# A change to a kernel

A Trainium2 kernel in raw Bass. Each change is traced through the code before it is run; then its result is given, and at the end why.

## The inputs

From the reference program:

~~~python
kernel_name = 'mk_seq_postln_d2_jaxref_r4_8e2c39'
~~~

The reference program's inputs, by name, type and shape:

~~~text
L0_attn_x: float32 [4, 1024, 256]
L0_attn_Wq: float32 [256, 256]
L0_attn_Wk: float32 [256, 256]
L0_attn_Wv: float32 [256, 256]
L0_attn_Wo: float32 [256, 256]
L0_ffn_w_gate: int32 [768, 256]
L0_ffn_w_up: int32 [768, 256]
L0_ffn_w_down: int32 [256, 768]
L1_attn_Wq: float32 [256, 256]
L1_attn_Wk: float32 [256, 256]
L1_attn_Wv: float32 [256, 256]
L1_attn_Wo: float32 [256, 256]
L1_attn_lambda_q1: float32 [16]
L1_attn_lambda_k1: float32 [16]
L1_attn_lambda_q2: float32 [16]
L1_attn_lambda_k2: float32 [16]
L1_attn_ln_w: float32 [32]
L1_attn_ln_b: float32 [32]
L1_ffn_wqkv: float32 [2, 256, 1536]
L1_ffn_q_scale: float32 [2, 64]
L1_ffn_k_scale: float32 [2, 64]
L1_ffn_wo: float32 [2, 512, 256]
L1_ffn_ln_g: float32 [2, 256]
L1_ffn_ln_b: float32 [2, 256]
L1_ffn_w1: float32 [2, 256, 1364]
L1_ffn_b1: float32 [2, 1364]
L1_ffn_w2: float32 [2, 682, 256]
L1_ffn_b2: float32 [2, 256]
~~~

## The kernel

This version passes the check below. Parts that the changes do not touch are left out, as marked.

~~~python
import numpy as np
from collections import Counter
from contextlib import ExitStack
import concourse.bass as bass
from concourse import mybir
F32 = mybir.dt.float32
F32R = mybir.dt.float32r
I32 = mybir.dt.int32
ALU = mybir.AluOpType
ACT = mybir.ActivationFunctionType
AX = mybir.AxisListType
LAMBDA_INIT = 0.8 - 0.6 * float(np.exp(-0.3 * 12))
NB, S, D = 4, 1024, 256
NT = NB * S // 128
# ... lines 15 to 21 stand in the diff
        "act d_exp": 1.2, "dve d_soft": 0.2, "pe d_flip": 0.44, "act d_flip": 0.62, "pe d_rb": 0.95,
# ... lines 23 to 30 stand in the diff
       "pe d_sim1": 14.2, "dve d_max0": 10, "dve d_max1": 21.1, "act d_exp0": 15.7, "act d_exp1": 28,
       "pe d_flip0": 7.3, "pe d_flip1": 26.1, "act d_flip0": 33.8, "act d_flip1": 1.7, "dve d_soft0": 20.3,
       "dve d_soft1": 6.8, "pe d_w0": 28.7, "pe d_w1": 11.6, "pe d_rb": 38.8, "act d_rb": -13.6, "dve d_o": 26.2,
       "act d_o": 33.1, "dve d_ol": 37.8, "pe d_wo": 18.2, "dve d_wo": 38.7, "dve n_st": 61.7, "pool n_st": 28.3,
       "dve n_nm": 37.8, "d_x": -1.3}
class Plan:
    def __init__(self):
        self.steps, self.total, self.value = [], Counter(), {}
        self.slot, self.room, self.placed = {}, {}, set()
    def add(self, kind, *i, **marks):
        for eng, n in marks.items():
            self.value[eng, kind, i] = (self.total[eng], self.total[eng] + n)
            self.total[eng] += n
        self.steps.append((kind, i, frozenset(marks)))
        self.placed.add((kind, i))
    def land(self, name, n, kind, *i):
        self.total[name] += 16 * n
        self.value["dma", kind, i] = (name, self.total[name])
    def take(self, ring, kind, *i):
        self.slot[kind, i], self.room[kind, i] = ring.idle.pop(0)
# ... lines 51 to 54 left out
class Ring:
    def __init__(self, slots, *after):
        self.idle = [(s, after) for s in slots]
    def give(self, slot, *after):
        self.idle.append((slot, after))
    def drop(self, slot):
        return self.idle.pop([s for s, _ in self.idle].index(slot))
# ... lines 62 to 64 left out
    def wait_ge(self, sem, value):
        if value > self.seen.get(sem.name, 0):
            self.e.wait_ge(sem, value)
            self.seen[sem.name] = value
# ... lines 69 to 81 left out
        for _ in g:
            pass
def raw32(ap):
    return ap.bitcast(F32)
# ... lines 86 to 92 left out
def build(nc, A, out):
    with ExitStack() as ctx:
        def sem(name):
            return ctx.enter_context(nc.semaphore(name))
# ... lines 97 to 108 left out
        keep = nc.dram_tensor("keep", (128, NT, D), F32, kind="Internal").ap()
        shared = sbin(ctx, "shared", [128, 8 * S], F32R)
        tables = sbin(ctx, "tables", [128, 2 * S])
        scl = sbin(ctx, "scl", [128, 2, 2, 64])
        wqkv = shared[:, 0:6144].rearrange("p (a b n) -> p a b n", a=2, b=2)
        xpos = tables[:, :].rearrange("p (a b c) -> p a b c", a=4, b=8)
# ... lines 115 to 204 left out
        def hidden(j):
            return slice(0, HT) if j < 5 else slice(0, 62)
        weights = {}
        def weight(key, raw, hi, lo, src, scale=None, by=("act", "dve"), after=()):
# ... lines 209 to 213 left out
        P = Plan()
        slot, room = P.slot, P.room
        def weight_in(ring, name, raws, key, hi, lo, src, scale=None, by=("act", "dve"), after=()):
# ... lines 217 to 343 left out
        def plan_c():
# ... lines 345 to 425 left out
            def finish_head(n, sh):
                yield
                yield
                b, s16 = n // 4, 4 * (n % 4) + sh
                if s16 % 2:
                    P.take(bank, "c_ft", n, sh)
                    P.take(tmps, "c_odd", n, sh)
                    P.add("c_ft", n, sh, pe=1, dve=3, pool=1)
                    tmps.give(slot["c_odd", (n, sh)], ("pool", "c_ft", n, sh))
# ... lines 435 to 441 stand in the diff
                P.take(tmps, "c_n1", b, u)
                P.add("c_n1", b, u, act=1)
                yield
                P.add("c_n2", b, u, dve=1, pool=2)
# ... lines 446 to 483 stand in the diff
                    key = ("qkv", 0, j, k)
                    P.take(tmps, "w_in", key)
# ... lines 486 to 492 left out
                    for _ in range(3):
                        yield
# ... lines 495 to 501 stand in the diff
            ahead = (y for n in range(16) for y in maxima(n))
            def lead(count_of):
# ... lines 504 to 552 left out
            for k, later in enumerate(weigh()):
# ... lines 554 to 562 left out
                    back.insert(0, rotated(b + 1))
                advance(back if later else post)
# ... lines 565 to 592 stand in the diff
            tqs = Ring([0])
            over_at, engine_at, blocked, ready = {}, Counter(), {}, []
# ... lines 595 to 601 stand in the diff
                for r in refs:
                    if r not in P.value:
                        blocked.setdefault(r, []).append(o)
                if not o["left"]:
                    free(o)
# ... lines 607 to 610 left out
            def settle(refs):
                for r in refs:
                    for o in blocked.pop(r, ()):
                        o["left"] -= 1
                        if not o["left"]:
                            free(o)
# ... lines 617 to 624 left out
            def run(until):
                while ready:
                    times = [starts(o) for o in ready]
                    first = min(times)
                    if first >= until:
                        return
                    t, _, k = min((o["due"], k, k) for k, o in enumerate(ready) if times[k] <= first + EPS)
                    o, t = ready.pop(k), times[k]
                    for r, kind, *v in o["takes"]:
                        P.take(r, kind, *v)
                    ref = (o["eng"], o["kind"], o["i"])
                    engine_at[o["eng"]] = over_at[ref] = t + o["took"]
                    if o["place"]:
                        o["place"](t + o["took"])
                    else:
                        P.add(o["kind"], *o["i"], **{o["eng"]: o["n"]})
                    for r, kind, *v in o["gives"]:
                        r.give(slot[kind, tuple(v)], (o["eng"], o["kind"], *o["i"]))
                        r.idle.sort(key=room_at)
                    settle([ref])
            def fetch(due, key, hi, lo, src, after):
                def begin(t):
                    weight_in(raws, "raw_d", d_raw, key, hi, lo, src, None, ("act", "pool"), after)
# ... lines 648 to 654 stand in the diff
                op(due, "act", "w_out", (key,), after=[("sp", "w_in", key)], gives=[(room_of_raws, "raw", *key)], place=split)
            room_of_raws = Ring(range(2))
# ... lines 657 to 665 left out
            def fetch_w1(due, l, j, *after):
                ws = slice(2 * HT * j, 2 * HT * (j + 1) if j < 5 else 11 * HT + 2)
# ... lines 668 to 675 left out
            def window(l, win):
# ... lines 677 to 682 left out
                def put(eng, kind, *i, n_of=1, after=(), **rings):
                    wait = DUE[f"{eng} {kind}" + (str(i[0]) if kind in BY_HALF else "")]
                    op(due + wait, eng, kind, n + i, n_of, list(after) + behind(eng, kind, *i), **rings)
                if win % 4 == 0:
                    last = [("pe", "d_v", *ago(1))] if g else []
# ... lines 688 to 691 left out
                    for k in range(2):
# ... lines 693 to 695 left out
                        op(due + DUE["d_x"], "dve", "d_x", w4 + (k,), 1, [("act", "d_x", *w4, k)] + [("dve", "d_x", *w4, 0)] * k,
                           gives=[(bank, "d_x", *w4, k)])
                rows_split = ("dve", "d_x", *w4, 1)
                for j in range(2):
# ... lines 700 to 706 stand in the diff
                    put("act", "d_turn", j, after=[("pe", "d_turn", *n, j)] + behind("pe", "d_sim", 1, k=3) * j,
                        gives=[(bank, "d_turn", *n, j)])
# ... lines 709 to 711 left out
                put("dve", "d_scale", after=[("dve", "d_add", *n), ("pool", "d_r", *n)] + behind("pe", "d_turn", 1),
                    gives=[(tqs, "d_tq", *n)])
# ... lines 714 to 749 left out
            def ffn(l, bk):
                n, b = (l, bk), 8 * l + bk
                before = divmod(b - 1, 8)
                chain, pace = [], PERIOD * 4 * SPREAD / 19
                def put(k, eng, kind, *i, n_of=1, after=(), **rings):
                    op(PERIOD * (4 * b + 3) + LATE + pace * k, eng, kind, n + i, n_of, after, **rings)
                def product(kind, *i, after=(), **rings):
                    put(len(chain), "pe", kind, *i, after=list(after) + chain[-1:] + ([("pe", "f_down", *before, 5)] if not chain and b else []),
                        **rings)
                    chain.append(("pe", kind, *n, *i))
# ... lines 760 to 773 stand in the diff
                    if j < 5:
                        product("f_a", j, after=loaded, takes=[(bank, "f_a", *n, j)])
                    if j > 0:
                        down(j - 1)
                    def ones(t, j=j):
                        P.add("f_hp", *n, j, dve=1)
# ... lines 780 to 800 stand in the diff
                for win in range(NT):
                    window(l, win)
                for bk in range(8):
                    ffn(l, bk)
# ... lines 805 to 828 stand in the diff
                fetch_w2(1, 0, j, *done)
            run(1e8)
# ... lines 831 to 833 left out
        P.land("x0", 1, "x_in", 0)
        P.add("x_in", 0)
# ... lines 836 to 845 stand in the diff
        sems = {"pe": sem("tensor_done"), "act": sem("scalar_done"), "dve": sem("vector_done"), "pool": sem("gpsimd_done")}
        for name in sorted({v[0] for (eng, *_), v in P.value.items() if eng == "dma"}):
            sems[name] = sem("landed_" + name)
        PE, SC, VE, GP = sems["pe"], sems["act"], sems["dve"], sems["pool"]
# ... lines 850 to 856 stand in the diff
                    count[e] = P.value[e, kind, i][1]
        kinds = {kind for kind, *_ in P.steps}
        def of(eng, kind, i, part=None):
            assert kind in kinds or eng == "dma", kind
            if kind in ends:
                return sems[eng], ends[kind][eng]
# ... lines 863 to 865 left out
            lo, hi = P.value.get((eng, kind, i), (0, 0))
            return sems[eng], hi if part is None else lo + part
        def pe(kind, *i):
            return of("pe", kind, i)
        def act(kind, *i, part=None):
            return of("act", kind, i, part)
        def dve(kind, *i, part=None):
            return of("dve", kind, i, part)
        def pool(kind, *i, part=None):
            return of("pool", kind, i, part)
        def dma(kind, *i):
            return of("dma", kind, i)
        def freed(kind, *i):
            return [of(eng, k, tuple(j)) for eng, k, *j in room[kind, i]]
# ... lines 880 to 885 left out
            return dve("n_nm", "c", tile) if tile < 24 else dve("n_nm", "c4", (tile - 24) // 4)
# ... lines 887 to 892 left out
        for kind, i, marks in P.steps:
# ... lines 894 to 901 left out
        def tensor(e):
# ... lines 903 to 1202 left out
            def f_x(l, bk, k):
                p = bank_of("f_x", l, bk, k)
                w.wait_ge(*dve("n_nm", "d", l, 4 * bk + 3))
                for s in freed("f_x", l, bk, k):
                    w.wait_ge(*s)
# ... lines 1208 to 1214 stand in the diff
                                [(d_w1[:, 0, k, js], d_w1[:, 1, k, js], d_hb[:, 0, k, :], d_hb[:, 1, k, :]) for k in range(2)])
            def f_g(l, bk, j):
                c0 = 2 * HT * j
                js = slice(c0 + HT, c0 + 2 * HT) if j < 5 else slice(c0, c0 + 126)
                f_side("f_g", js, l, bk, j).then_inc(PE, 1)
            def f_a(l, bk, j):
                f_side("f_a", slice(2 * HT * j, 2 * HT * j + HT), l, bk, j).then_inc(PE, 1)
# ... lines 1222 to 1228 stand in the diff
                            w.wait_ge(*s)
                for i in range(4):
# ... lines 1231 to 1235 left out
            play("pe", dict(b_begin=b_begin, d_begin=d_begin, a_x=a_x, a_q=a_q, a_kv=a_kv, a_kt=a_kt_,
                      a_state=a_state, a_am=a_am_, a_out=a_out, a_ot=a_ot, a_at=a_at_, a_wo=a_wo_, b_x=b_x, b_g=b_g_, b_u=b_u,
                      b_down=b_down, c_x=c_x, c_val=c_val, c_rot=c_rot, c_max=c_max, c_row=c_row, c_s0=c_s0, c_s=c_s, c_w=c_w,
                      c_ft=c_ft, c_ot=c_ot, c_wo=c_wo, d_x=d_x, d_v=d_v_, d_qk=d_qk, d_turn=d_turn, d_sim=d_sim,
# ... lines 1240 to 1244 left out
        def scalar(e):
            w = Once(e)
            def b_begin():
# ... lines 1248 to 1389 left out
            def d_rb(l, win):
# ... lines 1391 to 1393 left out
                w.wait_ge(*pe("d_rb", l, win))
                e.activation(d_of[:, :], bank_of("d_rb", l, win), ACT.Copy).then_inc(SC, 1)
            def d_o(l, win):
                n = 32 * l + win
                if n:
# ... lines 1399 to 1404 stand in the diff
                w.wait_ge(*dma("d_const"))
                if n:
                    w.wait_ge(*dve("f_mul", *divmod((n - 1) // 6, 8), (n - 1) % 6))
                w.wait_ge(*pe("f_g", l, bk, j))
                e.activation(d_ge[m, :], bank_of("f_g", l, bk, j)[g, :], ACT.Gelu,
                             bias=d_b1[g, l, 6 + j:7 + j]).then_inc(SC, 1)
# ... lines 1411 to 1417 stand in the diff
                for eng in ("pe", "act", "pool"):
                    w.wait_ge(*of(eng, "b_begin", ()))
# ... lines 1420 to 1423 left out
            def d_begin():
# ... lines 1425 to 1428 left out
            def w_out(key):
                v, hi, lo, src, scale, by, after = weights[key]
# ... lines 1431 to 1436 left out
            def n_st(stage, *i):
                st = st_of(stage, *i)
                if stage == "d":
                    l, win = i
                    if win % 8 == 0:
                        w.wait_ge(*dve("d_hs", l, win))
                    w.wait_ge(*dma("d_hs", l, win))
                    srcs = [[x[:, win, 0:128], d_hs[slot["d_hs", (l, win)]][:, :]]]
# ... lines 1445 to 1451 stand in the diff
                n = 0
                for t, src in enumerate(srcs):
# ... lines 1454 to 1459 left out
            def n_nm(stage, *i):
# ... lines 1461 to 1638 left out
                e.tensor_tensor(at[:, 1, :], bank_of("c_ot", b, q)[:, 0:256], raw32(at[:, 0, :]), ALU.subtract).then_inc(VE, 1)
# ... lines 1640 to 1642 left out
                e.tensor_tensor(x[:, tile, :], x[:, tile, :], bank_of("c_wo", b, q)[:, 0:256], ALU.add).then_inc(VE, 1)
# ... lines 1644 to 1655 left out
            def d_ss_(l, win):
# ... lines 1657 to 1659 left out
                w.wait_ge(*act("d_qk", l, win, 1))
                e.tensor_reduce(st[:, 0, :], d_tq[:, 1, :, :].rearrange("p j (h d) -> p (j h) d", h=8), AX.X, ALU.add).then_inc(VE, 1)
            def d_rope(l, win, j):
                p3 = bank_of("d_qk", l, win, j).rearrange("p (h d) -> p h d", h=8)
# ... lines 1664 to 1670 stand in the diff
                e.tensor_tensor(m1[:, :, 0:32], p3[:, :, 32:64], sn[:, :, 0:32], ALU.mult).then_inc(VE, 1)
                e.tensor_tensor(m1[:, :, 32:64], p3[:, :, 0:32], sn[:, :, 32:64], ALU.mult).then_inc(VE, 1)
# ... lines 1673 to 1720 left out
                e.tensor_tensor(x[:, win, :], x[:, win, :], bank_of("d_wo", l, win)[:, 0:256], ALU.add).then_inc(VE, 1)
            def d_hs_(l, win):
                if win % 8 == 0:
                    e.memset(d_hs[slot["d_hs", (l, win)]][0:1, :], 0.0).then_inc(VE, 1)
            def f_x(l, bk, k):
                w.wait_ge(*dma("d_const"))
                for s in freed("f_hx", l, bk, k):
                    w.wait_ge(*s)
# ... lines 1729 to 1734 stand in the diff
                    w.wait_ge(*s)
                w.wait_ge(*act("f_ge", l, bk, j))
# ... lines 1737 to 1739 left out
                e.scalar_tensor_tensor(d_hf[slot["f_hf", (l, bk, j)]][m, :], p[m, :],
                                       d_b1[m, l, j:j + 1], d_ge[m, :], ALU.add, ALU.mult).then_inc(VE, 1)
            def f_hp(l, bk, j):
                if j == 5:
                    hp = d_hp[slot["f_hp", (l, bk, j)]]
                    for s in freed("f_hp", l, bk, j):
                        w.wait_ge(*s)
                    e.memset(raw32(hp[32:64, 0, :]), 1.0)
# ... lines 1748 to 1753 stand in the diff
                    e.tensor_tensor(x[:, tile, :], x[:, tile, :],
                                    bank_of("f_acc", l, bk, j // 2)[:, 256 * (j % 2):256 * (j % 2) + 256],
                                    ALU.add).then_inc(VE, 1)
            play("dve", dict(b_begin=b_begin, c_begin=c_begin, d_begin=d_begin, ident=ident_, w_out=w_out, n_st=n_st, n_nm=n_nm, a_x=a_x,
                      a_q=a_q, a_kv=a_kv, a_state=a_state, a_mask=a_mask, a_ot=a_ot, a_at=a_at_, a_wo=a_wo_, b_x=b_x, b_u=b_u,
# ... lines 1759 to 1765 stand in the diff
                for eng in ("pe", "act", "dve"):
                    w.wait_ge(*of(eng, "b_begin", ()))
# ... lines 1768 to 1771 left out
            def d_begin():
                for eng in ("pe", "act", "dve"):
                    w.wait_ge(*of(eng, "d_begin", ()))
            def w_out(key):
                v, hi, lo, src, scale, by, after = weights[key]
# ... lines 1777 to 1849 left out
            def c_n2(b, u):
# ... lines 1851 to 1856 left out
            def c_n3(b, u):
                if (b, u) != (3, 3):
                    o4 = c_oo[b % 2][:, :, 64 * u:64 * u + 64].rearrange("p t (h c) -> p t h c", h=2)
                    wb, bb = [v[:, :].unsqueeze(1).unsqueeze(1).broadcast_to([128, 4, 2, 32]) for v in (c_lnw, c_lnb)]
                    r3 = c_rm[u % 2][:, 2, :].rearrange("p (t h) -> p t h", t=8).unsqueeze(3).broadcast_to([128, 8, 2, 32])
                    w.wait_ge(*pool("c_n2", b, u))
                    e.tensor_tensor(o4, o4, r3, ALU.mult).then_inc(GP, 1)
                    w.wait_ge(*pool("c_n3", b, u, part=1))
                    e.tensor_tensor(o4[:, 0:4], o4[:, 0:4], wb, ALU.mult).then_inc(GP, 1)
                    w.wait_ge(*pool("c_n3", b, u, part=2))
                    e.tensor_tensor(o4[:, 0:4], o4[:, 0:4], bb, ALU.add).then_inc(GP, 1)
# ... lines 1868 to 1881 stand in the diff
                w.wait_ge(*dve("d_ss", l, win))
                e.tensor_tensor(st[:, 1, :], st[:, 0, :], half[:, :], ALU.pow).then_inc(GP, 1)
                w.wait_ge(*pool("d_r", l, win, part=1))
                e.tensor_scalar(st[:, 2, 8:16], st[:, 1, 8:16], 1e12, None, ALU.min).then_inc(GP, 1)
                e.tensor_scalar(st[:, 2, 0:8], st[:, 1, 0:8], 1e12, -8.0, ALU.min, ALU.mult).then_inc(GP, 1)
            def f_x(l, bk, k):
                hf = d_hf[slot["f_hx", (l, bk, k)]]
                if bk or l:
                    w.wait_ge(*pe("f_g", *divmod(8 * l + bk - 1, 8), 5))
                w.wait_ge(*dve("f_x", l, bk, k))
                e.tensor_copy(d_hb[:, 0, k, :], hf[:, :]).then_inc(GP, 1)
                w.wait_ge(*pool("f_x", l, bk, k, part=1))
                e.tensor_tensor(d_hb[:, 1, k, :], hf[:, :], raw32(d_hb[:, 0, k, :]), ALU.subtract).then_inc(GP, 1)
            def f_hp(l, bk, j):
                m, hp, hf = hidden(j), d_hp[slot["f_hp", (l, bk, j)]], d_hf[slot["f_hf", (l, bk, j)]]
                for s in freed("f_hp", l, bk, j):
                    w.wait_ge(*s)
                w.wait_ge(*dve("f_mul", l, bk, j))
                e.tensor_copy(hp[m, 0, :], hf[m, :]).then_inc(GP, 1)
# ... lines 1901 to 1909 stand in the diff
                      d_r=d_r, f_x=f_x, f_hp=f_hp, f_r3=f_r3))
        def sync(e):
            w = Once(e)
            def b_begin():
                for eng in ("pe", "act", "dve", "pool"):
                    w.wait_ge(*of(eng, "b_begin", ()))
# ... lines 1916 to 1923 left out
            def d_begin():
# ... lines 1925 to 1932 left out
                landed = sems[P.value["dma", "w_in", (key,)][0]]
# ... lines 1934 to 1967 left out
            def c_row(n, sh):
                i, r, landed = n % 2, 64 * (sh % 2) + 48, sems[f"row{n % 2}{sh}"]
# ... lines 1970 to 1972 left out
                w.wait_ge(*dve("c_row", n, sh))
# ... lines 1974 to 1985 stand in the diff
                e.dma_start(keep[:, 4 * i:4 * i + 4, :], x[:, 4 * i:4 * i + 4, :]).then_inc(sems[f"x{i}"], 16)
            def d_const():
                e.dma_start(d_mask[:, :, :], A["c_masks"]).then_inc(sems["consts"], 16)
                e.dma_start(d_b1[:, :, :], A["L1_ffn_b1"].rearrange("l p n -> p l n")).then_inc(sems["consts"], 16)
                for l in range(2):
                    e.dma_start(d_lg[:, l], A["L1_ffn_ln"][l]).then_inc(sems["consts"], 16)
            def d_hs_(l, win):
                s = slot["d_hs", (l, win)]
                hs, landed = d_hs[s], sems[f"hs{s}"]
                for t in freed("d_hs", l, win):
                    w.wait_ge(*t)
                w.wait_ge(*dve("d_wo", l, win))
# ... lines 1998 to 2004 stand in the diff
                else:
                    for j in range(6):
                        w.wait_ge(*pool("w_out", ("w2", 1, j, 0)))
                    w.wait_ge(*pool("w_out", ("w1", 1, 5)))
                    for k in range(2):
                        w.wait_ge(*pool("w_out", ("o", 1, k)))
                e.dma_start(d_r3[:, :, :], keep[:, 4 * bk:4 * bk + 4, :]).then_inc(sems["r3"], 16)
            def store(i):
                w.wait_ge(*dve("n_nm", "f", i))
# ... lines 2014 to 2020 stand in the diff
        @block.tensor
        def _(e):
            tensor(e)
        @block.scalar
        def _(e):
            scalar(e)
        @block.vector
        def _(e):
            vector(e)
        @block.gpsimd
        def _(e):
            gpsimd(e)
        @block.sync
        def _(e):
# ... lines 2035 to 2045 left out
    hi = np.arange(0, 64, 2, dtype=f4)
# ... lines 2047 to 2078 left out
    w1 = np.zeros((2, 256, 11 * HT + 2), np.float32)
# ... lines 2080 to 2109 left out
~~~

## The check

Each version is built for the chip and then run in the instruction-level simulator with its race detector on. The run must end, and the outputs must be finite and agree with the reference within bounds. A version can fail by a data race, a semaphore race, a deadlock, NaN or inf, wrong values, a read of memory that it has not written, or a refusal by the build. The simulator fills memory that was never written with NaN and refuses most reads of bytes that still belong to an earlier tile. The race detector takes semaphore waits and drains, with what follows from them, as order. Queue order serves between TensorE's matmuls and transposes, except in the row-tile case below; on another engine it does not order a compute instruction's write after an earlier compute instruction's read, whatever the distance. It also counts as data races, when nothing orders them, two engines on one PSUM bank and 32-partition quadrant, reads included; two matmuls from different row tiles of one tiling mode into one bank and quadrant; and two Pool instructions in which different Q7 cores both read or both write the same 16 partitions, the cores being counted from each operand's start partition. A wait on an engine's compute instruction covers its earlier compute instructions. Most reads of SBUF or PSUM bytes last written under another tensor's name are refused, padding included.

## Change 1, to the kernel above

~~~diff
--- before.py
+++ after.py
@@ -15,7 +15,7 @@
 HT = 124
 LEAD = 32
 TURN = (0, 2, 1, 3)
-PERIOD, LATE, SPREAD, AHEAD, EPS, LAG = 22.3, 67.7, 1.34, 10, 0.14, 0.05
+PERIOD, LATE, SPREAD, EPS, LAG = 22.3, 67.7, 1.34, 0.14, 0.05
 TOOK = {"pe d_x": 0.44, "act d_x": 0.62, "dve d_x": 0.72, "dve d_xs": 0.1, "pe d_qk": 1.5, "act d_qk": 0.62,
         "pe d_v": 1.5, "act d_v": 0.62, "dve d_ss": 1.25, "pool d_r": 3.7, "dve d_rope": 1.6, "dve d_add": 1.45,
         "dve d_scale": 0.72, "pe d_turn": 0.44, "act d_turn": 0.62, "pe d_sim": 0.92, "dve d_max": 1.12,
@@ -23,8 +23,11 @@
         "act d_rb": 0.62, "pe d_w": 1, "dve d_o": 0.72, "act d_o": 0.66, "dve d_ol": 0.72, "pe d_wo": 1.45,
         "dve d_wo": 0.46, "dve n_st": 0.7, "pool n_st": 0.95, "dve n_nm": 0.55, "pe f_x": 0.44, "dve f_x": 0.72,
         "pool f_x": 2.55, "pe f_g": 1.5, "pe f_a": 1.5, "act f_ge": 0.66, "dve f_mul": 0.72, "pool f_hp": 2.55,
-        "pe f_down": 1.53, "dve f_add": 1.75, "pool f_r3": 5, "sp w_in": 2.6, "act w_out": 2.2, "sp d_tabs": 3,
-        "pool d_scl": 6}
+        "pe f_down": 1.53, "dve f_add": 1.75, "pool f_r3": 2.6, "sp w_in": 2.6, "act w_out": 0.65, "pool w_out": 1.3,
+        "sp d_tabs": 5, "pool d_scl": 4.5, "sp r3_in": 3.5, "dve n_st f": 2.4, "pool n_st f": 1.4, "dve n_nm f": 1.9,
+        "act f_x": 0.62, "dve f_xl": 0.72, "dve f_hl": 0.72, "act f_hp": 0.62, "dve f_hp": 0.72, "act c_n1": 0.62, "dve c_n2": 0.7, "pool c_n2": 3.3,
+        "dve c_n3": 2.6, "pe c_ot": 0.25, "act c_ot": 0.38, "dve c_ot": 0.42, "pe c_wo": 0.74, "dve c_wo": 0.42,
+        "dve n_st c4": 2.4, "pool n_st c4": 1.4, "dve n_nm c4": 1.9, "sp keep": 0.1}
 BY_HALF = ("d_sim", "d_max", "d_exp", "d_flip", "d_soft", "d_w")
 DUE = {"pe d_qk": 14.6, "act d_qk": 4.9, "dve d_rope": 9.9, "pe d_turn": 4.9, "act d_turn": -9, "dve d_ss": 26.5,
        "pool d_r": 14.7, "dve d_add": -6, "dve d_scale": 2.1, "pe d_v": 15.5, "act d_v": 22.6, "pe d_sim0": 21.9,
@@ -435,7 +438,7 @@
                     bank.give(slot["c_ft", (n, sh)], ("dve", "c_ft", n, sh))
                 else:
                     P.use(bank, "dve", "c_ft", n, sh, pe=1, dve=2)
-                if s16 % 4 == 3:
+                if s16 % 4 == 3 and (b, s16) != (3, 15):
                     post.append(normalise(b, s16 // 4))
                 yield
             def normalise(b, u):
@@ -446,38 +449,30 @@
                 tmps.give(slot["c_n1", (b, u)], ("dve", "c_n2", b, u))
                 for _ in range(3):
                     yield
-                P.add("c_n3", b, u, **({"dve": 5} if (b, u) == (3, 3) else {"pool": 5}))
+                P.add("c_n3", b, u, pool=5)
                 normed.add((b, u))
                 yield
-            def project(b, q, group=None):
+            def project(b, q):
                 while any((b, u) not in normed for u in range(4)):
                     yield
                 tile = 8 * b + q
                 P.use(bank, "dve", "c_ot", b, q, pe=1, act=1, dve=1)
                 yield
-                if group is not None:
-                    yield
                 P.use(bank, "dve", "c_wo", b, q, pe=1, dve=1)
-                if group is None:
-                    yield
-                    P.add("n_st", "c", tile, dve=2, pool=2)
-                    yield
-                    yield
-                    P.add("n_nm", "c", tile, dve=1)
-                    done_tiles.add(tile)
-                else:
-                    group.append(tile)
-                    if len(group) % 4 == 0:
-                        P.add("n_st", "c4", len(group) // 4 - 1, dve=8, pool=2)
-                        yield
-                        P.add("n_nm", "c4", len(group) // 4 - 1, dve=4)
+                yield
+                P.add("n_st", "c", tile, dve=2, pool=2)
+                yield
+                yield
+                P.add("n_nm", "c", tile, dve=1)
+                done_tiles.add(tile)
                 yield
             def advance(jobs):
                 while jobs and next(jobs[0], "end") == "end":
                     jobs.pop(0)
             def prepare():
-                P.land("tabs", 1, "d_tabs", 0)
-                P.add("d_tabs", 0)
+                for k in range(2):
+                    P.land("tabs", 1, "d_tabs", 0, k)
+                    P.add("d_tabs", 0, k)
                 for i in range(6):
                     j, k = (2, 0, 1)[i // 2], i % 2
                     js = slice(512 * j, 512 * j + 512)
@@ -495,7 +490,8 @@
                     P.add("w_out", key, pool=2)
                     tmps.give(s, ("pool", "w_out", key))
                     yield
-                P.add("d_scl", 0, pool=6)
+                for k in range(2):
+                    P.add("d_scl", 0, k, pool=6)
             normed, done_tiles = set(), set()
             post = []
             back = []
@@ -565,28 +561,16 @@
                 if k % 256 == 255:
                     while back:
                         advance(back)
+            while post:
+                advance(post)
             P.add("d_begin")
-            spare = Ring(range(2, 4), *[(e, "d_begin") for e in ("pe", "act", "dve", "pool")])
-            bank.idle = list(spare.idle)
-            def tail():
-                while post:
-                    advance(post)
-                    yield
-                group, n = [], 0
-                jobs = [project(3, q, group) for q in range(8)]
-                while jobs:
-                    n += 1
-                    for g in list(jobs[:min(n, 3)]):
-                        if next(g, "end") == "end":
-                            jobs.remove(g)
-                    yield
-            return tail(), bank
+            return tmps
         def keep_rows(i):
             P.land(f"x{i}", 1, "keep", i)
             P.add("keep", i)
-        def plan_d(tail, spare):
+        def plan_d(tmps):
             over = [(e, "d_begin") for e in ("pe", "act", "dve", "pool")]
-            raws, bank, acc = Ring(range(2)), Ring((0, 1, 4, 5, 6, 7), *over), Ring([])
+            raws, bank, acc = Ring(range(2)), Ring((0, 1, 4, 5, 6, 7), *over), Ring((2, 3), *over)
             P.land("consts", 4, "d_const")
             P.add("d_const")
             hfs, hps, sms, pts, qts, sss, hss = [Ring(range(n)) for n in (2, 2, 2, 2, 2, 3, 2)]
@@ -595,7 +579,7 @@
             def room_at(item):
                 return max([over_at.get((e, k, tuple(v)), 0.0) + LAG for e, k, *v in item[1]] or [0.0])
             def op(due, eng, kind, i, n=1, after=(), takes=(), gives=(), place=None):
-                took = TOOK[f"{eng} {kind}"]
+                took = TOOK.get(f"{eng} {kind} {i[0] if i else None}") or TOOK[f"{eng} {kind}"]
                 refs = [(e, k, tuple(v)) for e, k, *v in after]
                 o = dict(due=due, eng=eng, took=took, kind=kind, i=i, n=n, refs=refs, takes=takes, gives=gives, place=place,
                          left=sum(r not in P.value for r in refs))
@@ -648,7 +632,7 @@
                 def split(t):
                     weight_out(raws, key)
                     raws.idle.sort(key=room_at)
-                    over_at["pool", "w_out", (key,)] = engine_at["pool"] = max(engine_at["pool"], t - 1.4) + 1.4
+                    over_at["pool", "w_out", (key,)] = engine_at["pool"] = max(engine_at["pool"], t + LAG) + TOOK["pool w_out"]
                     settle([("pool", "w_out", (key,))])
                 raw_free = dict(takes=[(room_of_raws, "raw", *key)])
                 op(due, "sp", "w_in", (key,), after=after, place=begin, **raw_free)
@@ -700,7 +684,7 @@
                     put("pe", "d_qk", j, after=[rows_split] + [("pool", "w_out", ("qkv", l, j, k)) for k in range(2)] +
                         [("pe", "d_qk", *n, 0)] * j, takes=[(bank, "d_qk", *n, j)] + [(tqs, "d_tq", *n)] * (1 - j))
                     put("act", "d_qk", j, after=[("pe", "d_qk", *n, j)])
-                    put("dve", "d_rope", j, n_of=3, after=[("dve", "d_ss", *n), ("act", "d_qk", *n, j)] + [("pool", "d_scl", l)] +
+                    put("dve", "d_rope", j, n_of=3, after=[("dve", "d_ss", *n), ("act", "d_qk", *n, j)] + [("pool", "d_scl", l, win % 8 // 4)] +
                         [("dve", "d_rope", *n, 0)] * j, gives=[(bank, "d_qk", *n, j)])
                     put("pe", "d_turn", j, after=[("dve", "d_scale", *n) if j else ("dve", "d_add", *n)],
                         takes=[(bank, "d_turn", *n, j)] + [(qts, "d_qt", *n)] * (1 - j))
@@ -760,14 +744,20 @@
                 for k in range(2):
                     product("f_x", k, after=[("dve", "n_nm", "d", l, 4 * bk + 3)], takes=[(bank, "f_x", *n, k)])
                     put(1, "dve", "f_x", k, after=[("pe", "f_x", *n, k)], takes=[(hfs, "f_hx", *n, k)], gives=[(bank, "f_x", *n, k)])
-                    put(1, "pool", "f_x", k, n_of=2, after=[("dve", "f_x", *n, k)] + ([("pe", "f_g", *before, 5)] if b else []),
-                        gives=[(hfs, "f_hx", *n, k)])
+                    free_rows = [("pe", "f_g", *before, 5)] if b else []
+                    if b == 15:
+                        put(1, "act", "f_x", k, after=[("dve", "f_x", *n, k)] + free_rows)
+                        put(1, "dve", "f_xl", k, after=[("act", "f_x", *n, k)], gives=[(hfs, "f_hx", *n, k)])
+                    else:
+                        put(1, "pool", "f_x", k, n_of=2, after=[("dve", "f_x", *n, k)] + free_rows, gives=[(hfs, "f_hx", *n, k)])
+                rows_split = ("dve", "f_xl", *n, 1) if b == 15 else ("pool", "f_x", *n, 1)
+                part_split = ("dve", "f_hl") if b == 15 else ("pool", "f_hp")
                 def down(j):
-                    product("f_down", j, after=[("pool", "f_hp", *n, j), ("pool", "w_out", ("w2", l, j, 0))],
+                    product("f_down", j, after=[(*part_split, *n, j), ("pool", "w_out", ("w2", l, j, 0))],
                             takes=[(acc, "f_acc", *n, k) for k in range(2 if j == 0 else 0)], gives=[(hps, "f_hp", *n, j)])
                 for j in range(6):
                     both = "f_a" if j < 5 else "f_g"
-                    loaded = [("pool", "f_x", *n, 1), ("pool", "w_out", ("w1", l, j))]
+                    loaded = [rows_split, ("pool", "w_out", ("w1", l, j))]
                     product("f_g", j, after=loaded, takes=[(bank, "f_g", *n, j)])
                     last = [("dve", "f_mul", *(n if j else before), (j - 1) % 6)] if j or b else []
                     put(len(chain), "act", "f_ge", j, after=[("pe", "f_g", *n, j)] + last, gives=[(bank, "f_g", *n, j)] * (j < 5))
@@ -780,21 +770,29 @@
                         P.add("f_mul", *n, j, dve=1)
                     put(len(chain), "dve", "f_mul", j, after=[("act", "f_ge", *n, j), ("pe", both, *n, j)],
                         takes=[(hfs, "f_hf", *n, j), (hps, "f_hp", *n, j)], gives=[(bank, both, *n, j)], place=ones if j == 5 else None)
-                    put(len(chain), "pool", "f_hp", j, n_of=2, after=[("dve", "f_mul", *n, j)], gives=[(hfs, "f_hf", *n, j)])
+                    if b == 15:
+                        put(len(chain), "act", "f_hp", j, after=[("dve", "f_mul", *n, j)])
+                        put(len(chain), "dve", "f_hl", j, after=[("act", "f_hp", *n, j)], gives=[(hfs, "f_hf", *n, j)])
+                    else:
+                        put(len(chain), "pool", "f_hp", j, n_of=2, after=[("dve", "f_mul", *n, j)], gives=[(hfs, "f_hf", *n, j)])
                     if (l, bk) == (0, 7):
                         fetch_w1(0, 1, j, ("pe", both, l, bk, j))
                         fetch_w2(0, 1, j, ("pe", "f_down", l, bk, j))
                 down(5)
                 kept = 4 * bk + (3 if bk % 2 else 4)
-                put(len(chain), "dve", "f_add", n_of=4, after=[("pe", "f_down", *n, 5)] + [("dma", "d_hs", l, t) for t in range(4 * bk, kept + 1)],
+                hs_read = [("dma", "d_hs", l, t) for t in range(4 * bk, kept + 1)]
+                put(len(chain), "dve", "f_add", n_of=4, after=[("pe", "f_down", *n, 5)] + hs_read + [("pool", "f_r3", bk)] * l,
                     gives=[(acc, "f_acc", *n, k) for k in range(2)])
                 if l:
-                    def restore(t):
-                        P.land("r3", 1, "f_r3", bk)
-                        P.add("f_r3", bk, pool=1)
+                    def load(t):
+                        P.land("r3", 1, "r3_in", bk)
+                        P.add("r3_in", bk)
                     t = PERIOD * (4 * b + 4) + LATE + pace * 19
-                    op(t, "pool", "f_r3", (bk,), 1, [("dve", "f_add", 1, bk)] + [("pool", "f_r3", bk - 1)] * (bk > 0), place=restore)
-                    op(t, "dve", "n_st", ("f", bk), 8, [("pool", "f_r3", bk)])
+                    op(t, "sp", "r3_in", (bk,), after=([("pool", "f_r3", bk - 1)] if bk else
+                       [("pool", "w_out", ("w2", 1, j, 0)) for j in range(6)] + [("pool", "w_out", ("w1", 1, 5))] +
+                       [("pool", "w_out", ("o", 1, k)) for k in range(2)]), place=load)
+                    op(t, "pool", "f_r3", (bk,), 1, [("sp", "r3_in", bk), ("dve", "n_nm", "d", 1, 4 * bk + 3)] + hs_read)
+                    op(t, "dve", "n_st", ("f", bk), 8, [("dve", "f_add", 1, bk)])
                     op(t, "pool", "n_st", ("f", bk), 2, [("dve", "n_st", "f", bk)])
                     op(t, "dve", "n_nm", ("f", bk), 4, [("pool", "n_st", "f", bk)])
             for l in range(2):
@@ -805,24 +803,36 @@
             for j in range(3):
                 fetch_qkv(0, 1, j, ("pe", "d_qk", 0, 31, j) if j < 2 else ("pe", "d_v", 0, 31))
             fetch_o(0, 1, ("pe", "d_wo", 0, 31))
-            def tabs_in(t):
-                P.land("tabs", 1, "d_tabs", 1)
-                P.add("d_tabs", 1)
-            op(0, "sp", "d_tabs", (1,), after=[("dve", "d_rope", 0, NT - 1, 1)], place=tabs_in)
-            op(0, "pool", "d_scl", (1,), 6, after=[("sp", "d_tabs", 1)])
-            t = AHEAD
-            for _ in tail:
-                t += 1.0
-                settle([r for r in blocked if r in P.value])
-                run(t)
-            P.add("c_over")
-            done = [(e, "c_over") for e in ("pe", "act", "dve", "pool")]
-            keep_rows(6)
-            keep_rows(7)
-            settle([r for r in blocked if r in P.value])
-            acc.idle = spare.idle
-            P.value.update({(*d, ()): (0, 0) for d in done})
-            engine_at["sp"] = t
+            for k in range(2):
+                def tabs_in(t, k=k):
+                    P.land("tabs", 1, "d_tabs", 1, k)
+                    P.add("d_tabs", 1, k)
+                op(0, "sp", "d_tabs", (1, k), after=[("dve", "d_rope", 0, NT - 5 + 4 * k, 1)], place=tabs_in)
+                op(0, "pool", "d_scl", (1, k), 6, after=[("sp", "d_tabs", 1, k)])
+            def last_rows():
+                op(-99, "act", "c_n1", (3, 3), 1, [("pool", "c_ft", 15, 3)], [(tmps, "c_n1", 3, 3)])
+                op(-99, "dve", "c_n2", (3, 3), 1, [("act", "c_n1", 3, 3)], gives=[(tmps, "c_n1", 3, 3)])
+                op(-99, "pool", "c_n2", (3, 3), 2, [("dve", "c_n2", 3, 3)])
+                op(-99, "dve", "c_n3", (3, 3), 5, [("pool", "c_n2", 3, 3)])
+                for q in range(8):
+                    i, chain = (3, q), [("pe", "c_wo", 3, q - 2)] * (q > 1)
+                    op(q - 90, "pe", "c_ot", i, 1, [("dve", "c_n3", 3, 3)] + [("pe", "c_ot", 3, q - 1)] * (q > 0), [(acc, "c_ot", *i)])
+                    op(q - 90, "act", "c_ot", i, 1, [("pe", "c_ot", *i)] + chain)
+                    op(q - 90, "dve", "c_ot", i, 1, [("act", "c_ot", *i)], gives=[(acc, "c_ot", *i)])
+                    op(q - 90, "pe", "c_wo", i, 1, [("dve", "c_ot", *i)], [(acc, "c_wo", *i)])
+                    op(q - 90, "dve", "c_wo", i, 1, [("pe", "c_wo", *i)] + [("dve", "c_wo", 3, q - 1)] * (q > 0), gives=[(acc, "c_wo", *i)])
+                for k in range(2):
+                    n = ("c4", k)
+                    op(-80, "dve", "n_st", n, 8, [("dve", "c_wo", 3, 4 * k + 3)])
+                    op(-80, "pool", "n_st", n, 2, [("dve", "n_st", *n)])
+                    op(-80, "dve", "n_nm", n, 4, [("pool", "n_st", *n)])
+                def keep_last(t):
+                    for i in (6, 7):
+                        keep_rows(i)
+                        settle([("dma", "keep", (i,))])
+                op(-80, "sp", "keep", (), after=[("dve", "n_nm", "c4", k) for k in range(2)], place=keep_last)
+            last_rows()
+            done = [("pe", "c_wo", 3, 7), ("act", "c_ot", 3, 7), ("dve", "c_wo", 3, 7), ("pool", "c_n2", 3, 3)]
             fetch_o(0, 0, *done)
             for j in range(6):
                 fetch_w1(1, 0, j, *done)
@@ -836,10 +846,10 @@
         plan_a()
         P.add("b_begin")
         P.land("scl", 4, "scl")
-        tail, spare = plan_c()
+        tmps = plan_c()
         for i in range(6):
             keep_rows(i)
-        plan_d(tail, spare)
+        plan_d(tmps)
         for i in range(8):
             P.land(f"x{i}", 1, "store", i)
             P.add("store", i)
@@ -850,7 +860,7 @@
         ends = {}
         count = Counter()
         for kind, i, marks in P.steps:
-            if kind in ("b_begin", "d_begin", "c_over"):
+            if kind in ("b_begin", "d_begin"):
                 ends[kind] = {e: count[e] for e in ("pe", "act", "dve", "pool")}
             for e in marks:
                 if (e, kind, i) in P.value:
@@ -1208,7 +1218,7 @@
                 turned(e, [(p[:, 128 * j:128 * j + 128], d_hn[:, j, 128 * k:128 * k + 128]) for j in range(4)]).then_inc(PE, 1)
             def f_side(kind, js, l, bk, j):
                 w.wait_ge(*pool("w_out", ("w1", l, j)))
-                w.wait_ge(*pool("f_x", l, bk, 1))
+                w.wait_ge(*(dve("f_xl", l, bk, 1) if (l, bk) == (1, 7) else pool("f_x", l, bk, 1)))
                 for s in freed(kind, l, bk, j):
                     w.wait_ge(*s)
                 return products(e, bank_of(kind, l, bk, j)[0:js.stop - js.start, :],
@@ -1222,7 +1232,7 @@
             def f_down(l, bk, j):
                 kk, hp = hidden(j) if j < 5 else slice(0, 63), d_hp[slot["f_hp", (l, bk, j)]]
                 w.wait_ge(*pool("w_out", ("w2", l, j, 0)))
-                w.wait_ge(*pool("f_hp", l, bk, j))
+                w.wait_ge(*(dve("f_hl", l, bk, j) if (l, bk) == (1, 7) else pool("f_hp", l, bk, j)))
                 if j == 0:
                     for k in range(2):
                         for s in freed("f_acc", l, bk, k):
@@ -1399,6 +1409,16 @@
                     w.wait_ge(*pe("d_wo", *divmod(n - 1, 32)))
                 w.wait_ge(*dve("d_o", l, win))
                 e.activation(d_ot[:, 0, :], d_of[:, :], ACT.Copy).then_inc(SC, 1)
+            def f_x(l, bk, k):
+                w.wait_ge(*pe("f_g", l, bk - 1, 5))
+                w.wait_ge(*dve("f_x", l, bk, k))
+                e.activation(d_hb[:, 0, k, :], d_hf[slot["f_hx", (l, bk, k)]][:, :], ACT.Copy).then_inc(SC, 1)
+            def f_hp(l, bk, j):
+                m, hp, hf = hidden(j), d_hp[slot["f_hp", (l, bk, j)]], d_hf[slot["f_hf", (l, bk, j)]]
+                for s in freed("f_hp", l, bk, j):
+                    w.wait_ge(*s)
+                w.wait_ge(*dve("f_mul", l, bk, j))
+                e.activation(hp[m, 0, :], hf[m, :], ACT.Copy).then_inc(SC, 1)
             def f_ge(l, bk, j):
                 m, n = hidden(j), 6 * (8 * l + bk) + j
                 g = m if j < 5 else slice(64, 126)
@@ -1411,7 +1431,7 @@
             play("act", dict(b_begin=b_begin, c_begin=c_begin, d_begin=d_begin, w_out=w_out, a_x=a_x, a_kv=a_kv, a_kt=a_kt_, a_out=a_out,
                       a_at=a_at_, b_x=b_x, b_g=b_g_, b_hp=b_hp_, c_x=c_x, c_n1=c_n1, c_hi=c_hi, c_ones=c_ones, c_lam=c_lam, c_row=c_row,
                       c_s=c_s, c_o=c_o, c_ot=c_ot, d_x=d_x, d_v=d_v_, d_qk=d_qk, d_turn=d_turn, d_exp=d_exp, d_flip=d_flip,
-                      d_rb=d_rb, d_o=d_o, f_ge=f_ge))
+                      d_rb=d_rb, d_o=d_o, f_x=f_x, f_hp=f_hp, f_ge=f_ge))
         def vector(e):
             w = Once(e)
             def b_begin():
@@ -1445,7 +1465,7 @@
                 else:
                     srcs = [[x[:, t, :]] for t in norm_tiles(stage, i)]
                 if stage == "f":
-                    w.wait_ge(*pool("f_r3", i[0]))
+                    w.wait_ge(*dve("f_add", 1, i[0]))
                 elif stage != "d":
                     w.wait_ge(*(dve("a_wo", i[0]) if stage == "a" else dve("b_add", i[0], 1) if stage == "b" else
                                 dve("c_wo", *divmod(i[0], 8)) if stage == "c" else dve("c_wo", 3, 4 * i[0] + 3)))
@@ -1664,7 +1684,7 @@
                 cs = xpos[:, 2 * j, win % 8, :].unsqueeze(1).broadcast_to([128, 8, 64])
                 sn = xpos[:, 2 * j + 1, win % 8, :].unsqueeze(1).broadcast_to([128, 8, 64])
                 m0, m1 = [d_tq[:, i, j].rearrange("p (h d) -> p h d", h=8) for i in range(2)]
-                w.wait_ge(*pool("d_scl", l))
+                w.wait_ge(*pool("d_scl", l, win % 8 // 4))
                 w.wait_ge(*act("d_qk", l, win, j))
                 w.wait_ge(*dve("d_ss", l, win))
                 e.tensor_tensor(m0, p3, cs, ALU.mult).then_inc(VE, 1)
@@ -1729,6 +1749,14 @@
                 w.wait_ge(*pe("f_x", l, bk, k))
                 e.tensor_scalar(d_hf[slot["f_hx", (l, bk, k)]][:, :], bank_of("f_x", l, bk, k), d_lg[:, l, 0, k:k + 1],
                                 d_lg[:, l, 1, k:k + 1], ALU.mult, ALU.add).then_inc(VE, 1)
+            def f_xl(l, bk, k):
+                hi = raw32(d_hb[:, 0, k, :])
+                w.wait_ge(*act("f_x", l, bk, k))
+                e.tensor_tensor(d_hb[:, 1, k, :], d_hf[slot["f_hx", (l, bk, k)]][:, :], hi, ALU.subtract).then_inc(VE, 1)
+            def f_hl(l, bk, j):
+                m, hp, hf = hidden(j), d_hp[slot["f_hp", (l, bk, j)]], d_hf[slot["f_hf", (l, bk, j)]]
+                w.wait_ge(*act("f_hp", l, bk, j))
+                e.tensor_tensor(hp[m, 1, :], hf[m, :], raw32(hp[m, 0, :]), ALU.subtract).then_inc(VE, 1)
             def f_mul(l, bk, j):
                 m = hidden(j)
                 for s in freed("f_hf", l, bk, j):
@@ -1748,6 +1776,8 @@
                     e.memset(raw32(hp[32:64, 1, :]), 0.0).then_inc(VE, 1)
             def f_add(l, bk):
                 w.wait_ge(*pe("f_down", l, bk, 5))
+                if l:
+                    w.wait_ge(*pool("f_r3", bk))
                 for j in range(4):
                     tile = 4 * bk + j
                     w.wait_ge(*dma("d_hs", l, tile if tile % 8 == 7 else tile + 1))
@@ -1759,7 +1789,7 @@
                       b_add=b_add, c_x=c_x, c_val=c_val, c_rot=c_rot, c_part=c_part, c_max=c_max, c_mm=c_mm_, c_row=c_row,
                       c_lam=c_lam, c_ft=c_ft, c_n2=c_n2, c_n3=c_n3, c_ot=c_ot, c_wo=c_wo, d_xs=d_xs, d_x=d_x, d_ss=d_ss_,
                       d_rope=d_rope, d_add=d_add, d_scale=d_scale, d_max=d_max, d_soft=d_soft, d_o=d_o, d_ol=d_ol, d_wo=d_wo_, d_hs=d_hs_, f_x=f_x, f_mul=f_mul,
-                      f_hp=f_hp, f_add=f_add))
+                      f_hp=f_hp, f_xl=f_xl, f_hl=f_hl, f_add=f_add))
         def gpsimd(e):
             w = Once(e)
             def b_begin():
@@ -1868,14 +1898,15 @@
                     e.tensor_tensor(o4[:, 4:8], o4[:, 4:8], wb, ALU.mult).then_inc(GP, 1)
                     w.wait_ge(*pool("c_n3", b, u, part=4))
                     e.tensor_tensor(o4[:, 4:8], o4[:, 4:8], bb, ALU.add).then_inc(GP, 1)
-            def d_scl(l):
+            def d_scl(l, k):
+                ws = slice(4 * k, 4 * k + 4)
                 w.wait_ge(*dma("scl"))
-                w.wait_ge(*dma("d_tabs", l))
+                w.wait_ge(*dma("d_tabs", l, k))
                 for i in range(2):
-                    s3 = scl[:, l, i, :].unsqueeze(1).broadcast_to([128, 8, 64])
-                    e.tensor_tensor(xpos[:, 2 * i], xpos[:, 2 * i], s3, ALU.mult).then_inc(GP, 1)
+                    s3 = scl[:, l, i, :].unsqueeze(1).broadcast_to([128, 4, 64])
+                    e.tensor_tensor(xpos[:, 2 * i, ws], xpos[:, 2 * i, ws], s3, ALU.mult).then_inc(GP, 1)
                     for a, bb in ((0, 32), (32, 0)):
-                        t = xpos[:, 2 * i + 1, :, a:a + 32]
+                        t = xpos[:, 2 * i + 1, ws, a:a + 32]
                         e.tensor_tensor(t, t, s3[:, :, bb:bb + 32], ALU.mult).then_inc(GP, 1)
             def d_r(l, win):
                 st = d_ss[slot["d_ss", (l, win)]]
@@ -1901,9 +1932,12 @@
                 w.wait_ge(*pool("f_hp", l, bk, j, part=1))
                 e.tensor_tensor(hp[m, 1, :], hf[m, :], raw32(hp[m, 0, :]), ALU.subtract).then_inc(GP, 1)
             def f_r3(bk):
-                xs = x[:, 4 * bk:4 * bk + 4, :]
-                w.wait_ge(*dma("f_r3", bk))
-                w.wait_ge(*dve("f_add", 1, bk))
+                xs, last = x[:, 4 * bk:4 * bk + 4, :], 4 * bk + 3
+                w.wait_ge(*dma("r3_in", bk))
+                for t in range(4 * bk, 4 * bk + 4):
+                    w.wait_ge(*dve("d_wo", 1, t))
+                w.wait_ge(*dma("d_hs", 1, last if last % 8 == 7 else last + 1))
+                w.wait_ge(*dve("n_nm", "d", 1, last))
                 e.tensor_tensor(xs, xs, d_r3[:, :, :], ALU.add).then_inc(GP, 1)
             play("pool", dict(b_begin=b_begin, c_begin=c_begin, d_begin=d_begin, w_out=w_out, n_st=n_st, a_const=a_const, a_qz=a_qz_,
                       a_sum=a_sum, b_hp=b_hp_, c_fill=c_fill, c_sum=c_sum, c_part=c_part, c_ft=c_ft, c_n2=c_n2, c_n3=c_n3, d_scl=d_scl,
@@ -1974,12 +2008,9 @@
                 for k in range(2):
                     e.dma_start(raw32(c_qst[i][r + k:r + k + 1, sh // 2, :]).rearrange("o (q n) -> o q n", q=8),
                                 raw32(c_mr[nth[n, sh] % 3][:, k, :])).then_inc(landed, 16)
-            def d_tabs(l):
-                if l:
-                    w.wait_ge(*dve("d_rope", 0, NT - 1, 1))
-                else:
-                    w.wait_ge(*dve("c_rot", 3, 1, 1, 1))
-                e.dma_start(xpos, A["c_xpos"]).then_inc(sems["tabs"], 16)
+            def d_tabs(l, k):
+                w.wait_ge(*(dve("d_rope", 0, NT - 5 + 4 * k, 1) if l else dve("c_rot", 3, 1, 1, 1)))
+                e.dma_start(xpos[:, :, 4 * k:4 * k + 4], A["c_xpos"][:, :, 4 * k:4 * k + 4]).then_inc(sems["tabs"], 16)
             def keep_(i):
                 for t in range(4 * i, 4 * i + 4):
                     w.wait_ge(*x_by(0, t))
@@ -1998,7 +2029,7 @@
                 if win % 8:
                     e.dma_start(hs[0:1, :], x[127:128, win - 1, 128:256]).then_inc(landed, 16)
                 e.dma_start(hs[1:128, :], x[0:127, win, 128:256]).then_inc(landed, 16)
-            def f_r3(bk):
+            def r3_in(bk):
                 w.wait_ge(*dma("keep", bk))
                 if bk:
                     w.wait_ge(*pool("f_r3", bk - 1))
@@ -2014,7 +2045,7 @@
                 e.dma_start(xout[:, 4 * i:4 * i + 4, :], x[:, 4 * i:4 * i + 4, :]).then_inc(sems[f"x{i}"], 16)
             play("sp", dict(b_begin=b_begin, c_begin=c_begin, d_begin=d_begin, ident=ident_, x_in=x_in, w_in=w_in, a_const=a_const,
                       c_tabs=c_tabs, c_fill=c_fill, c_stack=c_stack, c_row=c_row, d_tabs=d_tabs, keep=keep_, d_const=d_const, d_hs=d_hs_,
-                      f_r3=f_r3, store=store))
+                      r3_in=r3_in, store=store))
             for i in range(8):
                 e.wait_ge(sems[f"x{i}"], P.total[f"x{i}"])
         block = ctx.enter_context(nc.Block())
~~~

### Trace

1. Hunks in order.
 - Constants: `AHEAD` goes; `TOOK` gains entries; these are planner times only.
 - `post.append(normalise...)` skips (3,15); `c_n3` in `normalise` becomes `pool=5`; `project` loses `group`.
 - `prepare`: `d_tabs` and `d_scl` become two halves each; both tables land on semaphore `tabs`.
 - `plan_c` drains `post`, then adds `d_begin` and returns `tmps`; `acc` becomes banks 2, 3.
 - `op` looks up `TOOK` by first index; `split` changes planned times.
 - `d_rope` waits on its half of `d_scl`.
 - Block b = 15: `f_x` and `f_hp` split into act plus dve `f_xl`, `f_hl`, on `d_hb`, `d_hp`, `d_hf`.
 - `f_r3`: its load becomes `r3_in`; the add goes before `f_add`.
 - `tabs_in` for layer 1 in halves; `last_rows` replaces `tail`; `c_over` goes.
 - Handlers on PE, act, dve, pool and sp follow these.

2. `last_rows`. The chain is act `c_n1`, dve `c_n2`, pool `c_n2`, dve `c_n3` (5 marks). The pool `c_n2` and dve `c_n2` are separate steps of one kind, but `P.value` is keyed by engine, so both keep their values. `tmps` is taken by `c_n1` and given by dve `c_n2`, as in `normalise`. The unit (3,3) is not appended to `post`, so it is not planned twice. The other three units of batch 3 still go through `post`.

3. PSUM. Do banks 2 and 3 clash between `c_ot`/`c_wo` and `f_acc`? `acc = Ring((2, 3), *over)` carries the four `d_begin` ends. Each `c_ot` gives its slot on dve `c_ot`, each `c_wo` on dve `c_wo`. For q = 0, PE takes one bank, act and dve read it, and the slot returns; `c_wo` then takes a slot. `f_down` at j = 0 waits `freed("f_acc", l, bk, k)` for both. Banks 0, 1, 4..7 are a separate ring, so no bank is shared by live users.

4. Removal of `c_over`. The weights that used it now start after `done`: pe `c_wo` 3,7, act `c_ot` 3,7, dve `c_wo` 3,7 and pool `c_n2` 3,3. A wait on an engine's compute instruction covers its earlier compute instructions, so those four cover the last c work; dve `c_n3` is before `c_wo`. The keeps of 6 and 7 come after both `n_nm c4` operations, and `r3_in` waits `dma("keep", bk)`.

5. Block 15, `f_x`. Act waits `pe("f_g", 1, 6, 5)` (readers of the old `d_hb`) and `dve("f_x", ...)`, then writes `d_hb[:, 0, k]`. `f_xl` waits act `f_x` and writes half 1. PE `f_side` waits `dve("f_xl", 1, 7, 1)`. This covers k = 0 as well. The hf slot is given only by `f_xl`. Operands are SBUF on engines that may use it.

6. Block 15, `f_hp`. For j = 5, `ones` puts a dve memset of `hp[32:64, ...]` ahead of `f_mul`. Act waits `f_mul`, then writes rows 0:62, part 0, over rows 32..61; the wait covers the memset. `f_hl` waits act and writes part 1, so its write is after the memset too. `f_down` waits `dve("f_hl", ...)`, and rows up to 63 are written. The freed wait stands in act's `f_hp`, ahead of `f_hl` by semaphore.

7. Moved `f_r3`. It now changes x before `f_add`. Are there older readers of x? For bk = 0: `d_wo` of tiles 0..3 is awaited; `dma("d_hs", 1, 4)` covers the row-127 copy of tile 3; `n_nm("d", 1, 3)` covers the norm reads and the earlier hs copies. For bk = 7, last = 31 and 31 % 8 = 7, so `d_hs` 31 itself is awaited. `f_add` then waits `pool("f_r3", bk)`. `d_r3` is reloaded only after `pool("f_r3", bk - 1)`, and the semaphore `r3` has one load in flight at a time. The final `n_st` waits `f_add`.

8. Table regions. A half is `xpos[:, :, 4k:4k+4]`. For k = 0 in layer 1 the old readers have win % 8 in 0..3, the last being 27: `NT - 5 + 0` = 27. For k = 1 it is 31. `d_scl` scales only `ws`, and `d_rope` waits `win % 8 // 4`. Regions and indices agree; broadcast shapes are [128, 4, 64] against a four-window slice.

9. Table semaphore. `prepare` runs, for k = 0, 1, `P.land("tabs", 1, "d_tabs", 0, k)`. With T the total before, half 0 has target T+16, half 1 T+32. On sp, `d_tabs(0, 0)` waits `dve("c_rot", 3, 1, 1, 1)` and issues `.then_inc(sems["tabs"], 16)`. `d_tabs(0, 1)` asks the same wait, which `Once` suppresses because it is already seen, and issues at once on the same semaphore. No wait for half 0's landing stands in the handler.

10. Who waits at T+16? Pool `d_scl(0, 0)` runs `w.wait_ge(*dma("d_tabs", 0, 0))`, that is `tabs >= T+16`, with both DMAs in flight. Can half 1's increments meet it? The Trainium skill's page on DMA bandwidth and descriptors says a DMA's 16 counts come from engines that finish independently, that two DMAs in flight on one semaphore can let the earlier target pass before the earlier DMA has landed, and that completion is not FIFO per issuing engine. So eight counts from half 0 and eight from half 1, or all sixteen from half 1, meet it. This is a wait that different increments can meet. Before the change one table DMA of layer 0 stood here with one target.

11. Layer 1: half 0's target is T+48, half 1's T+64. DMA (1, 1) waits only for `d_rope` 0,31,1, which depends on layer 0's scaling and not on the landing of (1, 0). Pool's wait at T+48 has the same ambiguity, unless the schedule happens to order it. Layer 0 already shows the fault by construction.

12. Could another line serialise the two loads? The printed sp handler has none, and `Once.wait_ge` only removes waits. The `play` body is left out, so whether it adds anything cannot be read. Other streams keep distinct semaphores or order between loads: `hs{s}` by slot, `r3` behind the previous `f_r3`, `consts` with one final target of four loads. `tabs` is the exception.

13. Weighing: the last rows, block 15 and the moved add all close. The fault is the partial wait on `tabs`, present on every schedule because both loads are issued back to back. Its consequence is also an unordered pool read of the half-0 table, but the ambiguous wait itself is met first. Forecast: a semaphore race on `tabs` at `d_scl(0, 0)`.

Verdict before the run: it fails with a semaphore race (chance of passing: 14 in 100).

### Result

The version passed the check.

## Why change 1 passed

A near version deadlocked:

~~~text
DeadlockException: Deadlock detected!
simulate(): machine quiescent with 24 timeline(s) still parked — deadlock:
  core 0 I-15824: parked on SemWait { wait: SyncWait { sync_type: semaphore, id: 102, ant_name: Some("vector_done"), wait_mode: sem_ge_imm, wait_value: Some(3573), wait_reg: None }, receive_overhead_ns: 12 }
  core 0 I-23821: parked on SemWait { wait: SyncWait { sync_type: semaphore, id: 102, ant_name: Some("vector_done"), wait_mode: sem_ge_imm, wait_value: Some(3576), wait_reg: None }, receive_overhead_ns: 8 }
[cut]
~~~

From that version to this one:

~~~diff
--- before.py
+++ after.py
@@ -792,5 +792,5 @@
                        [("pool", "w_out", ("w2", 1, j, 0)) for j in range(6)] + [("pool", "w_out", ("w1", 1, 5))] +
                        [("pool", "w_out", ("o", 1, k)) for k in range(2)]), place=load)
-                    op(t, "pool", "f_r3", (bk,), 1, [("sp", "r3_in", bk)] + hs_read)
+                    op(t, "pool", "f_r3", (bk,), 1, [("sp", "r3_in", bk), ("dve", "n_nm", "d", 1, 4 * bk + 3)] + hs_read)
                     op(t, "dve", "n_st", ("f", bk), 8, [("dve", "f_add", 1, bk)])
                     op(t, "pool", "n_st", ("f", bk), 2, [("dve", "n_st", "f", bk)])
~~~

The easiest place to break is the moved `f_r3`. Its Pool handler now has `w.wait_ge(*dve("n_nm", "d", 1, last))`. That `n_nm` depends on Pool's own `n_st`, and Pool runs one instruction stream. So the planner must put `f_r3` after that `n_st` in Pool's order. The entry `("dve", "n_nm", "d", 1, 4 * bk + 3)` in the `op` call does this: `f_r3` becomes ready only once `n_nm` is placed.

The near version lacks only that entry. `hs_read` names the `d_hs` copies, which in the printed lines do not wait for the norm of tile `4 * bk + 3`. Pool could therefore reach `f_r3` first and wait for a `n_nm` whose statistics stood behind it. The message shows waits on `vector_done` for 3573 and 3576; that one of them is `f_r3`'s is likely, since it names no kind.

The half-table loads share `tabs`. In layer 0, `prepare` issues six weight loads and their Pool `w_out` steps before `d_scl`. The Trainium skill's DMA page says an increment lands after every earlier write of its SDMA engine, so those landings likely cover both halves. In layer 1 the second load waits for `d_rope` of window 31. Through the one-slot `tqs`, that likely follows a Pool `d_r` placed behind `d_scl(1, 0)`. The handler of `w_out` and the ring waits are left out, so both readings stay likely.

On a chip. No chip run of this version is shown, and a pass in the simulator leaves that open.

The trace in hindsight. Step 10 went wrong. From `.then_inc(sems["tabs"], 16)` twice it took both loads to be in flight when Pool runs `w.wait_ge(*dma("d_tabs", 0, 0))`. It did not ask what precedes that wait: `prepare` places `P.add("w_out", key, pool=2)` six times before `P.add("d_scl", 0, k, pool=6)`. Step 12 looked for order only in the sp handler, and step 13's "present on every schedule" was unsupported.

Step 11 stopped at `d_rope` 0,31,1 and did not follow `tqs = Ring([0])` back to Pool's `d_r` and the earlier `d_scl`. Its last sentence, that layer 0 shows the fault by construction, repeats the error of step 10.

Step 7 closed the run-time waits but never checked where the planner puts `f_r3` in Pool's stream, the one place where the near version deadlocked. Step 4 overstated: the four in `done` cover the projections, not the later `n_st` and `n_nm` of `c4`, which touch no weight buffer named there.

To carry over. When a planner orders each engine's stream, check that every wait added to a handler also stands as a dependency in the plan, above all one that leads back to the same engine. Before calling two loads on one semaphore a race, trace what the waiting engine and the second load have already waited for.
